# A change to a kernel

A Trainium2 kernel in Tile for eight cores. Each change is traced through the code before it is run; then its result is given, and at the end why.

## The inputs

From the reference program:

~~~python
kernel_name = 'mk_decoder_postln_d1_seqx_r8_822bce'
~~~

The reference program's inputs, by name, type and shape, before any split over the cores:

~~~text
x: bfloat16 [4, 256, 256]
ctx_1024: bfloat16 [4, 256, 128]
L0_attn_wq: bfloat16 [256, 256]
L0_attn_wk: bfloat16 [256, 64]
L0_attn_wv: bfloat16 [256, 64]
L0_attn_wo: bfloat16 [256, 256]
L0_xattn_Wq: bfloat16 [128, 128]
L0_xattn_bq: bfloat16 [128]
L0_xattn_Wk: bfloat16 [128, 128]
L0_xattn_bk: bfloat16 [128]
L0_ffn_Wr: bfloat16 [8, 256]
L0_ffn_Wg: bfloat16 [8, 176, 256]
L0_ffn_Wu: bfloat16 [8, 176, 256]
L0_ffn_Wd: bfloat16 [8, 256, 176]
L0_ffn_Wsg: bfloat16 [352, 256]
L0_ffn_Wsu: bfloat16 [352, 256]
L0_ffn_Wsd: bfloat16 [256, 352]
~~~

## The kernel

This version passes the check below.

~~~python
import numpy as np
import concourse.bass as bass
from concourse import mybir
F32 = mybir.dt.float32
BF = mybir.dt.bfloat16
FH = mybir.dt.float16
ALU = mybir.AluOpType
ACTF = mybir.ActivationFunctionType
AX = mybir.AxisListType
ALL = ("core_a", "core_b", "hbm")
PAIR = ("core_a", "core_b")
def input_shard_spec():
    return {
        "x": (PAIR, None, None),
        "ctx_1024": (PAIR, None, None),
        "L0_ffn_Wg": (ALL, None, None),
        "L0_ffn_Wu": (ALL, None, None),
        "L0_ffn_Wd": (ALL, None, None),
        "L0_ffn_Wsg": (ALL, None),
        "L0_ffn_Wsu": (ALL, None),
        "L0_ffn_Wsd": (None, ALL),
    }
def _constants():
    ident = np.eye(128, dtype=np.float32)
    bf_bits = (ident.view(np.uint32) >> 16).astype(np.uint16)
    fh_bits = ident.astype(np.float16).view(np.uint16)
    rmask = np.zeros((128, 4), np.float32)
    p = np.arange(128)
    rmask[p, (p // 8) % 4] = 1.0
    rm_bits = (rmask.view(np.uint32) >> 16).astype(np.uint16)
    masks = _masks().transpose(1, 0, 2).reshape(128, 256)
    return np.concatenate([bf_bits, rm_bits, masks, fh_bits], axis=1)
def _masks():
    out = np.zeros((2, 128, 2, 64), np.float32)
    key, i = np.arange(128)[:, None], np.arange(64)[None, :]
    for h in range(2):
        out[h, :, 0] = key <= 64 * h + i
        out[h, :, 1] = 128 + key <= 64 * (3 - h) + i
    return (out.view(np.uint32) >> 16).astype(np.uint16).reshape(2, 128, 128)
def kernel(tc, ins, outs):
    nc = tc.nc
    with (
        tc.sbuf_pool(name="sb", bufs=1) as sb,
        tc.psum_pool(name="ps", bufs=1) as ps,
        tc.manual_schedule(),
    ):
        _body(tc, nc, sb, ps, ins, outs[0])
def _body(tc, nc, sb, ps, ins, out):
    pid = nc.vector.partition_id()
    half = pid % 2
    cst_d = nc.inline_tensor(_constants(), name="cst")
    def big():
        return ps.tile([128, 2, 512], F32, name="big", bufs=2)
    def pa(shape, dt=F32):
        return ps.tile(shape, dt, name="pa", bufs=2)
    def rot(shape, dt=F32):
        return ps.tile(shape, dt, name="rot", bufs=2)
    cst = sb.tile([128, 516], mybir.dt.uint16, name="cst")
    idb = cst[:, 0:128].bitcast(BF)
    rmask = cst[:, 128:132].bitcast(BF)
    mtab = cst[:, 132:388].bitcast(BF).rearrange("p (h n) -> p h n", h=2)
    idh = cst[:, 388:516].bitcast(FH)
    xn = sb.tile([128, 2, 256], BF, name="xn")
    wk = sb.tile([128, 2, 64], BF, name="wk")
    wq = sb.tile([128, 2, 256], BF, name="wq")
    wv = sb.tile([128, 2, 64], BF, name="wv")
    gun = sb.tile([110, 2, 2, 256], BF, name="gun")
    dn = sb.tile([128, 2, 2, 110], BF, name="dn")
    ctx = sb.tile([128, 2, 128], BF, name="ctx")
    xw = sb.tile([128, 2, 128], BF, name="xw")
    xb = sb.tile([128, 2], BF, name="xb")
    wo = sb.tile([128, 2, 256], BF, name="wo")
    wr = sb.tile([8, 256], BF, name="wr")
    nc.sync.dma_start(out=cst[:, 0:132], in_=cst_d[:, 0:132])
    nc.scalar.dma_start(out=xn[:], in_=ins["x"][0].rearrange("(t p) d -> p t d", p=128))
    nc.sync.dma_start(out=wk[:], in_=ins["L0_attn_wk"][:, :].rearrange("(c p) n -> p c n", p=128))
    nc.scalar.dma_start(out=wq[:], in_=ins["L0_attn_wq"][:, :].rearrange("(c p) n -> p c n", p=128))
    nc.sync.dma_start(out=ctx[:], in_=ins["ctx_1024"][0].rearrange("(t p) c -> p t c", p=128))
    nc.scalar.preload_act_table(ACTF.Exp)
    nc.sync.dma_start(out=xw[:, 0], in_=ins["L0_xattn_Wq"][:, :])
    nc.sync.dma_start(out=xw[:, 1], in_=ins["L0_xattn_Wk"][:, :])
    nc.sync.dma_start(out=cst[:, 132:516], in_=cst_d[:, 132:516])
    for u, (we, ws) in enumerate((("L0_ffn_Wg", "L0_ffn_Wsg"), ("L0_ffn_Wu", "L0_ffn_Wsu"))):
        nc.sync.dma_start(out=gun[0:88, u], in_=ins[we][0].rearrange("(j p) d -> p j d", p=88))
        nc.gpsimd.dma_start(out=gun[88:110, u], in_=ins[ws][:, :].rearrange("(j p) d -> p j d", p=22))
    nc.gpsimd.dma_start(out=xb[:, 0:1], in_=ins["L0_xattn_bq"][:].unsqueeze(1))
    nc.gpsimd.dma_start(out=xb[:, 1:2], in_=ins["L0_xattn_bk"][:].unsqueeze(1))
    nc.sync.dma_start(out=wv[:], in_=ins["L0_attn_wv"][:, :].rearrange("(c p) n -> p c n", p=128))
    for c in range(2):
        nc.sync.dma_start(out=dn[:, c, :, 0:88], in_=ins["L0_ffn_Wd"][0, c * 128:(c + 1) * 128, :].rearrange("p (j f) -> p j f", j=2))
        nc.gpsimd.dma_start(out=dn[:, c, :, 88:110], in_=ins["L0_ffn_Wsd"][c * 128:(c + 1) * 128, :].rearrange("p (j f) -> p j f", j=2))
    for s in range(2):
        nc.sync.dma_start(out=wo[64 * s:64 * s + 64], in_=ins["L0_attn_wo"][128 * s:128 * s + 128, :].rearrange("(c p) n -> p c n", p=64))
    nc.gpsimd.dma_start(out=wr[:], in_=ins["L0_ffn_Wr"][:, :])
    vaug = sb.tile([128, 2, 8, 9], BF, name="vaug")
    p0 = sb.tile([128, 8, 4, 128], BF, name="p0")
    p1 = sb.tile([128, 8, 4, 128], BF, name="p1")
    jk = sb.tile([128, 512], BF, name="jk")
    nc.vector.memset(jk[:], 0.0)
    mhalf = sb.tile([128, 1], F32, name="mhalf")
    nc.vector.memset(mhalf[:], -0.5)
    nc.vector.memset(vaug[:], 1.0)
    nc.vector.memset(p1[:, :, :, 0:64], 0.0)
    def warm(dst, n):
        for _ in range(n):
            nc.tensor.matmul(dst, lhsT=jk[:, 0:128], rhs=jk[:], start=True, stop=True)
    xT = sb.tile([128, 2, 256], BF, name="xT")
    xTq = sb.tile([128, 2, 128], BF, name="xTq")
    warm(big()[:, 0], 4)
    xt_ps = [pa([128, 256], BF) for _ in range(2)]
    for c in range(2):
        for t in range(2):
            nc.tensor.transpose(xt_ps[c][:, t * 128:(t + 1) * 128], xn[:, t, c * 128:(c + 1) * 128], idb)
    wkd = sb.tile([128, 2, 8, 4, 8], BF, name="wkd")
    rmf = sb.tile([128, 4, 128], BF, name="rmf")
    msk = sb.tile([128, 2, 64], BF, name="msk")
    nc.vector.tensor_copy(rmf[:], rmask.unsqueeze(2).to_broadcast([128, 4, 128]))
    for c in range(2):
        nc.vector.tensor_copy(wkd[:, c], wk[:, c].rearrange("p (g d) -> p g d", d=8).unsqueeze(2).to_broadcast([128, 8, 4, 8]))
    nc.scalar.copy(xT[:, 0], xt_ps[0][:])
    nc.vector.tensor_copy(xT[:, 1], xt_ps[1][:])
    nc.vector.tensor_copy(xTq[:, :, 0:64], xT[:, :, bass.ds(half * 64, 64)])
    nc.vector.tensor_copy(xTq[:, :, 64:128], xT[:, :, bass.ds(192 - half * 64, 64)])
    kT = sb.tile([128, 2, 256], BF, name="kT")
    qT = sb.tile([128, 2, 128], BF, name="qT")
    qx = sb.tile([128, 2, 4, 128], BF, name="qx")
    k_ps = [rot([128, 256]) for _ in range(2)]
    q_ps = [big() for _ in range(2)]
    for t in range(2):
        for c in range(2):
            nc.tensor.matmul(k_ps[t][:], lhsT=wkd[:, c, 4 * t:4 * t + 4].rearrange("p g r d -> p (g r d)"), rhs=xT[:, c], start=c == 0, stop=c == 1)
        for c in range(2):
            nc.tensor.matmul(q_ps[t][:, 0, 0:128], lhsT=wq[:, c, t * 128:(t + 1) * 128], rhs=xTq[:, c], start=c == 0, stop=c == 1)
        nc.scalar.copy(kT[:, t], k_ps[t][:])
        nc.vector.tensor_copy(qT[:, t], q_ps[t][:, 0, 0:128])
        nc.vector.tensor_tensor(qx[:, t], qT[:, t:t + 1].to_broadcast([128, 4, 128]), rmf[:], ALU.mult)
    scale = 1.0 / np.sqrt(8.0)
    def s0(ga):
        s = big()
        for i in range(2):
            g = ga + i
            t, b = g // 4, 32 * (g % 4)
            nc.tensor.matmul(s[:, i], lhsT=kT[b:b + 32, t, 0:128], rhs=qx[b:b + 32, t].rearrange("p r q -> p (r q)"), start=True, stop=True)
        return s
    def e0(s, ga):
        nc.scalar.activation(p0[:, ga:ga + 2].rearrange("p g r q -> p (g r q)"), s[:].rearrange("p g n -> p (g n)"), ACTF.Exp, scale=scale)
    def m0(ga):
        dst = p0[:, ga:ga + 2, :, 0:64].rearrange("p g r q -> p (g r) q")
        nc.vector.tensor_tensor(dst, dst, msk[:, 0:1].to_broadcast([128, 8, 64]), ALU.mult)
    def s1(ga):
        s = big()
        for i in range(2):
            for t in range(2):
                b = 32 * ((ga + i) % 4)
                nc.tensor.matmul(s[:, i, t * 256:(t + 1) * 256], lhsT=kT[b:b + 32, t, 128:256], rhs=qx[b:b + 32, t, :, 64:128], start=True, stop=True)
        return s
    def e1(s, ga, i):
        dst = p1[:, ga + i:ga + i + 5:4, :, 64:128]
        nc.scalar.activation(dst, s[:, i].rearrange("p (t r q) -> p t r q", t=2, r=4), ACTF.Exp, scale=scale)
    def m1(ga, i, eng):
        for t in range(2):
            g = ga + i + 4 * t
            eng.tensor_tensor(p1[:, g, :, 64:128], p1[:, g, :, 64:128], msk[:, 1:2].to_broadcast([128, 4, 64]), ALU.mult)
    po = {}
    begun = set()
    def pv(g, kt):
        c = (g % 4) // 2
        src = p1 if kt else p0
        for r in range(4):
            slot = ((g // 4) * 2 + g % 2) * 4 + r
            nc.tensor.matmul(po[c][:, slot, :], lhsT=src[:, g, r, :], rhs=vaug[:, kt, g, :], start=c not in begun, stop=True, skip_group_check=True)
            begun.add(c)
    sA = s0(0)
    e0(sA, 0)
    ct_ps = rot([128, 4, 128], BF)
    for t in range(2):
        nc.tensor.transpose(ct_ps[:, t], ctx[:, t], idb)
    for t in range(2):
        nc.tensor.transpose(ct_ps[:, 2 + t], xw[:, t], idb)
    cT = sb.tile([128, 4, 128], BF, name="cT")
    nc.vector.tensor_copy(cT[:], ct_ps[:])
    sB = s0(4)
    e0(sB, 4)
    qk = sb.tile([128, 2, 256], F32, name="qk")
    qk_ps = [rot([128, 256]), pa([128, 256])]
    nc.vector.tensor_copy(msk[:].rearrange("p s q -> p (s q)"), mtab[:, bass.ds(half, 1)].rearrange("p o n -> p (o n)"))
    for i in range(2):
        nc.tensor.matmul(qk_ps[i][:], lhsT=cT[:, 2 + i], rhs=cT[:, 0:2].rearrange("p t n -> p (t n)"), start=True, stop=True)
        nc.vector.tensor_scalar(qk[:, i], qk_ps[i][:], xb[:, i:i + 1], None, ALU.add)
    wmg = sb.tile([128, 880], BF, name="wmg")
    wmd = sb.tile([110, 512], BF, name="wmd")
    wag = sb.tile([128, 8, 880], BF, name="wag")
    wad = sb.tile([110, 8, 512], BF, name="wad")
    gu_ps = pa([128, 2, 2, 2, 110], BF)
    for c in range(2):
        for u in range(2):
            for j in range(2):
                nc.tensor.transpose(gu_ps[:, c, u, j], gun[:, u, j, c * 128:(c + 1) * 128], idb[0:110, 0:110])
    nc.vector.tensor_copy(wmg[:], gu_ps[:].rearrange("p c u j f -> p (c u j f)"))
    sC = s1(0)
    e1(sC, 0, 0)
    e1(sC, 0, 1)
    en_ps = rot([128, 2, 256])
    for m in range(2):
        nc.tensor.matmul(en_ps[:, m], lhsT=qk[:, 0, m * 128:(m + 1) * 128], rhs=qk[:, 1], start=True, stop=True)
    sD = s0(2)
    e0(sD, 2)
    nmax = sb.tile([128, 2], F32, name="nmax")
    nc.vector.tensor_reduce(nmax[:], en_ps[:], AX.X, ALU.max, negate=True)
    ex = sb.tile([128, 2, 256], F32, name="ex")
    esum = sb.tile([128, 2], F32, name="esum")
    att = sb.tile([128, 2, 256], FH, name="att")
    for m in range(2):
        nc.scalar.activation(ex[:, m], en_ps[:, m], ACTF.Exp, bias=nmax[:, m:m + 1], accum_out=esum[:, m:m + 1])
    v_ps = rot([128, 2, 64])
    for t in range(2):
        for c in range(2):
            nc.tensor.matmul(v_ps[:, t], lhsT=xT[:, c, t * 128:(t + 1) * 128], rhs=wv[:, c], start=c == 0, stop=c == 1)
    nc.vector.tensor_copy(vaug[:, :, :, 0:8], v_ps[:].rearrange("p t (g d) -> p t g d", d=8))
    m0(0)
    m0(4)
    d_ps = pa([110, 2, 256], BF)
    for j in range(2):
        for c in range(2):
            nc.tensor.transpose(d_ps[:, j, c * 128:(c + 1) * 128], dn[:, c, j], idb)
    nc.vector.tensor_copy(wmd[:], d_ps[:].rearrange("p j d -> p (j d)"))
    with tc.collective(replica_groups=[list(range(8))], shared_outs=[wag[:], wad[:]], sems=2) as cc:
        inc = cc.remote_dma_broadcast_einops(wag[:], wmg[:], remote_sem=cc.sems[0], repeat="R p f -> S p R f")
        cc.wait_inc(cc.sems[0], inc, acquire=[wag[:]])
        cen = sb.tile([128, 2, 256], FH, name="cen")
        nc.gpsimd.memset(cen[:], -1.0 / 256)
        for t in range(2):
            nc.gpsimd.tensor_tensor(cen[:, t, t * 128:(t + 1) * 128], cen[:, t, t * 128:(t + 1) * 128], idh, ALU.add)
        inc = cc.remote_dma_broadcast_einops(wad[:], wmd[:], remote_sem=cc.sems[1], repeat="R p f -> S p R f")
        cc.wait_inc(cc.sems[1], inc, acquire=[wad[:]])
    wg_all = wag[:].rearrange("p r (c u j f) -> p r c u j f", c=2, u=2, j=2)
    wd_all = wad[:].rearrange("p r (j d) -> p r j d", j=2)
    m1(0, 0, nc.gpsimd)
    m1(0, 1, nc.gpsimd)
    sE = s0(6)
    e0(sE, 6)
    woT = sb.tile([128, 2, 256], BF, name="woT")
    wot_ps = rot([128, 2, 256], BF)
    for d in range(2):
        for c in range(2):
            nc.tensor.transpose(wot_ps[:, d, c * 128:(c + 1) * 128], wo[:, c, d * 128:(d + 1) * 128], idb)
    erec = sb.tile([128, 2], F32, name="erec")
    nc.vector.reciprocal(erec[:], esum[:])
    for m in range(2):
        nc.vector.tensor_scalar(att[:, m], ex[:, m], erec[:, m:m + 1], None, ALU.mult)
    nc.vector.tensor_copy(woT[:], wot_ps[:])
    po[0] = pa([128, 16, 9])
    po[1] = pa([128, 16, 9])
    for g in (0, 1, 4, 5):
        pv(g, 0)
    attc = sb.tile([128, 2, 256], FH, name="attc")
    at_ps = [rot([128, 256]) for _ in range(2)]
    for n in range(2):
        nc.tensor.matmul(at_ps[n][:], lhsT=idh, rhs=cen[:, n], start=True, stop=False)
        for m in range(2):
            nc.tensor.matmul(at_ps[n][:], lhsT=att[:, m, n * 128:(n + 1) * 128], rhs=cen[:, m], start=False, stop=m == 1)
    m0(2)
    sF = s1(2)
    e1(sF, 2, 0)
    e1(sF, 2, 1)
    nc.scalar.preload_act_table(ACTF.Silu)
    for n in range(2):
        nc.vector.tensor_copy(attc[:, n], at_ps[n][:])
    for g in (0, 4, 1, 5):
        pv(g, 1)
    m2_ps = rot([128, 2, 256])
    for c in range(2):
        for d in range(2):
            nc.tensor.matmul(m2_ps[:, c], lhsT=woT[:, d, c * 128:(c + 1) * 128], rhs=attc[:, d], start=d == 0, stop=d == 1)
    m0(6)
    y = sb.tile([128, 2, 16, 8], FH, name="y")
    rec = sb.tile([128, 2, 16], F32, name="rec")
    yT = sb.tile([128, 2, 128], FH, name="yT")
    m2 = sb.tile([128, 2, 256], FH, name="m2")
    def norm(c):
        nc.vector.reciprocal(rec[:, c], po[c][:, :, 8])
        nc.vector.tensor_tensor(y[:, c], po[c][:, :, 0:8], rec[:, c].unsqueeze(2).to_broadcast([128, 16, 8]), ALU.mult)
    def ytr(c):
        yt_ps = pa([128, 128], FH)
        nc.tensor.transpose(yt_ps[:], y[:, c].rearrange("p h d -> p (h d)"), idh)
        return yt_ps
    norm(0)
    nc.vector.tensor_copy(m2[:], m2_ps[:])
    m1(2, 0, nc.vector)
    m1(2, 1, nc.vector)
    for g in (2, 3, 6, 7):
        pv(g, 0)
    r2t_ps = rot([128, 2, 128])
    for m in range(2):
        for c in range(2):
            nc.tensor.matmul(r2t_ps[:, m], lhsT=attc[:, c, m * 128:(m + 1) * 128], rhs=xTq[:, c], start=m + c == 0, stop=False, skip_group_check=True)
    r12_ps = rot([128, 2, 256])
    for c in range(2):
        nc.tensor.matmul(r12_ps[:, 1], lhsT=xTq[:, c], rhs=attc[:, c], start=c == 0, stop=False, skip_group_check=True)
        nc.tensor.matmul(r12_ps[:, 0, c * 128:(c + 1) * 128], lhsT=xTq[:, c], rhs=idb, start=False, stop=False, skip_group_check=True)
    yt0 = ytr(0)
    nc.scalar.copy(yT[:, 0], yt0[:])
    for g in (2, 6, 3, 7):
        pv(g, 1)
    norm(1)
    def rmm(c):
        last = c == 1
        for m in range(2):
            nc.tensor.matmul(r2t_ps[:, m], lhsT=m2[:, c, m * 128:(m + 1) * 128], rhs=yT[:, c], start=False, stop=last, skip_group_check=True)
        nc.tensor.matmul(r12_ps[:, 0], lhsT=yT[:, c], rhs=wo[:, c], start=False, stop=last, skip_group_check=True)
        nc.tensor.matmul(r12_ps[:, 1], lhsT=yT[:, c], rhs=m2[:, c], start=False, stop=last, skip_group_check=True)
    rmm(0)
    yt1 = ytr(1)
    nc.vector.tensor_copy(yT[:, 1], yt1[:])
    rmm(1)
    wrT = sb.tile([128, 2, 8], BF, name="wrT")
    wrt_ps = pa([128, 2, 8], BF)
    for c in range(2):
        nc.tensor.transpose(wrt_ps[:, c], wr[:, c * 128:(c + 1) * 128], idb[0:8, 0:8])
    x2T = sb.tile([128, 2, 128], FH, name="x2T")
    nc.vector.tensor_copy(x2T[:].rearrange("p c q -> p (c q)"), r2t_ps[:].rearrange("p c q -> p (c q)"))
    nc.vector.tensor_copy(wrT[:], wrt_ps[:])
    sq = sb.tile([128, 256], BF, name="sq")
    var2 = sb.tile([128, 1], F32, name="var2")
    st = sb.tile([128, 6], F32, name="st")
    mv = sb.tile([128, 2], F32, name="mv")
    v2 = sb.tile([128, 1], F32, name="v2")
    e1v = sb.tile([128, 1], F32, name="e1v")
    rstd = sb.tile([128, 1], F32, name="rstd")
    nc.vector.bn_stats(st[:], r12_ps[:, 0])
    nc.scalar.activation(sq[:], r12_ps[:, 1], ACTF.Square, scale=1.0 / 16, accum_out=var2[:])
    nc.vector.bn_aggr(mv[:], st[:])
    nc.vector.tensor_scalar(e1v[:], mv[:, 1:2], 1e-5, 1e-5, ALU.add, ALU.mult)
    nc.gpsimd.tensor_tensor(v2[:], var2[:], e1v[:], ALU.add)
    nc.gpsimd.tensor_tensor(rstd[:], v2[:], mhalf[:], ALU.pow)
    sg = sb.tile([128, 10, 176], BF, name="sg")
    hh = sb.tile([128, 8, 2, 110], BF, name="hh")
    hrj = hh[:].rearrange("p r j f -> p (r j) f")
    x2 = sb.tile([128, 256], FH, name="x2")
    wts = sb.tile([128, 8], F32, name="wts")
    def gate(s, i, e):
        if e < 8:
            for c in range(2):
                nc.tensor.matmul(s[:, i, 0:352], lhsT=x2T[:, c], rhs=wg_all[:, e, c, :, :, 0:88], start=c == 0, stop=c == 1)
        else:
            for u in range(2):
                for c in range(2):
                    nc.tensor.matmul(s[:, i, 176 * u:176 * u + 176], lhsT=x2T[:, c], rhs=wg_all[:, 4 * (e - 8):4 * (e - 8) + 4, c, u, :, 88:110],
                                     start=c == 0, stop=c == 1)
    def act(s, n):
        nc.scalar.activation(sg[:, 2 * n:2 * n + 2], s[:, :, 0:176], ACTF.Silu, scale=rstd[:])
    def glu(s, n, pair):
        for i, e in enumerate(pair):
            if e < 8:
                nc.vector.scalar_tensor_tensor(hh[:, e, :, 0:88], sg[:, 2 * n + i].rearrange("p (j f) -> p j f", j=2), wts[:, e:e + 1],
                                               s[:, i, 176:352].rearrange("p (j f) -> p j f", j=2), ALU.mult, ALU.mult)
            else:
                nc.vector.scalar_tensor_tensor(hrj[:, 8 * (e - 8):8 * (e - 8) + 8, 88:110], sg[:, 2 * n + i].rearrange("p (j f) -> p j f", f=22), rstd[:],
                                               s[:, i, 176:352].rearrange("p (j f) -> p j f", f=22), ALU.mult, ALU.mult)
    hts = {}
    def tr(r0):
        ht_ps = rot([110, 4, 128], BF)
        for i in range(2):
            for j in range(2):
                nc.tensor.transpose(ht_ps[:, 2 * i + j], hh[:, r0 + i, j], idb)
        hts[r0] = ht_ps
    hT = sb.tile([110, 8, 2, 128], BF, name="hT")
    def cp(r0, eng):
        eng(hT[:, r0:r0 + 2].rearrange("p r j q -> p (r j) q"), hts[r0][:])
    def down(r0):
        for i in range(2):
            for j in range(2):
                nc.tensor.matmul(dn_ps[:], lhsT=hT[:, r0 + i, j], rhs=wd_all[:, r0 + i, j], start=False, stop=(r0 + i == 7 and j == 1))
    pairs = ((8, 9), (0, 1), (2, 3), (4, 5), (6, 7))
    ss = {}
    def gates(n):
        ss[n] = big()
        for i, e in enumerate(pairs[n]):
            gate(ss[n], i, e)
    gates(0)
    lg_ps = pa([128, 8])
    for c in range(2):
        nc.tensor.matmul(lg_ps[:], lhsT=x2T[:, c], rhs=wrT[:, c], start=c == 0, stop=c == 1)
    gates(1)
    top = sb.tile([128, 8], F32, name="top")
    nc.vector.max(top[:], lg_ps[:])
    dif = sb.tile([128, 8], F32, name="dif")
    nc.vector.tensor_scalar(dif[:], lg_ps[:], top[:, 0:1], 0.5, ALU.subtract, ALU.mult)
    sel = sb.tile([128, 8], F32, name="sel")
    nc.vector.tensor_scalar(sel[:], lg_ps[:], top[:, 1:2], None, ALU.is_ge)
    th = sb.tile([128, 8], F32, name="th")
    nc.scalar.activation(th[:], dif[:], ACTF.Tanh, scale=rstd[:])
    act(ss[0], 0)
    selr = sb.tile([128, 8], F32, name="selr")
    nc.vector.tensor_scalar(selr[:], sel[:], rstd[:], None, ALU.mult)
    den = sb.tile([128, 8], F32, name="den")
    nc.vector.tensor_scalar(den[:], th[:], -1.0, 1.0, ALU.mult, ALU.add)
    nc.vector.reciprocal(den[:], den[:])
    ee = sb.tile([128, 8], F32, name="ee")
    ssum = sb.tile([128, 1], F32, name="ssum")
    nc.vector.scalar_tensor_tensor(ee[:], th[:], 1.0, den[:], ALU.add, ALU.mult, accum_out=ssum[:])
    nc.vector.reciprocal(ssum[:], ssum[:])
    nc.vector.scalar_tensor_tensor(wts[:], ee[:], ssum[:], selr[:], ALU.mult, ALU.mult)
    glu(ss[0], 0, pairs[0])
    act(ss[1], 1)
    glu(ss[1], 1, pairs[1])
    nc.scalar.activation(x2[:], r12_ps[:, 1], ACTF.Copy, scale=rstd[:])
    dn_ps = pa([128, 256])
    for n in range(2, 5):
        gates(n)
        act(ss[n], n)
        if n == 2:
            nc.tensor.matmul(dn_ps[:], lhsT=idh, rhs=x2[:], start=True, stop=False)
        tr(2 * n - 4)
        glu(ss[n], n, pairs[n])
        cp(2 * n - 4, nc.scalar.copy)
        if n > 2:
            down(2 * n - 6)
    tr(6)
    down(4)
    cp(6, nc.vector.tensor_copy)
    down(6)
    st3 = sb.tile([128, 6], F32, name="st3")
    mv3 = sb.tile([128, 2], F32, name="mv3")
    nc.vector.bn_stats(st3[:], dn_ps[:])
    nc.vector.bn_aggr(mv3[:], st3[:])
    v3 = sb.tile([128, 1], F32, name="v3")
    rs3 = sb.tile([128, 1], F32, name="rs3")
    nc.gpsimd.tensor_scalar(v3[:], mv3[:, 1:2], 1e-5, None, ALU.add)
    nc.gpsimd.tensor_tensor(rs3[:], v3[:], mhalf[:], ALU.pow)
    res = sb.tile([128, 256], BF, name="res")
    nc.vector.tensor_scalar(res[:], dn_ps[:], mv3[:, 0:1], rs3[:], ALU.subtract, ALU.mult)
    every = sb.tile([128, 8, 256], BF, name="every")
    with tc.collective(replica_groups=[list(range(8))], shared_outs=[every[:]], sems=1) as cc:
        (recv,) = cc.sems
        inc = cc.remote_dma_broadcast_einops(every[:], res[:], remote_sem=recv, repeat="R p f -> S p R f")
        cc.wait_inc(recv, inc, acquire=[every[:]])
    ev = every[:].rearrange("p (b h) d -> p b h d", h=2)
    nc.scalar.dma_start(out=out[:, 64:192, :].rearrange("b p d -> p b d"), in_=ev[:, :, 1])
    ob = out[:, :, :].rearrange("b (k p) d -> p b k d", p=64)
    nc.sync.dma_start(out=ob[:, :, 0], in_=ev[0:64, :, 0])
    nc.sync.dma_start(out=ob[:, :, 3], in_=ev[64:128, :, 0])
~~~

## The check

Each version is built for the chip and then run in the instruction-level simulator with its race detector on. The run must end, and the outputs must be finite and agree with the reference within bounds. A version can fail by a data race, a semaphore race, a deadlock, NaN or inf, wrong values, a read of memory that it has not written, or a refusal by the build. The simulator fills memory that was never written with NaN and refuses most reads of bytes that still belong to an earlier tile. Tile gives a tile its slot at its first write; tiles of one tag take their slots in the order in which the code first writes them, while other ready work may be reordered; a deadlock over slots is found when the kernel is built.

## Change 1, to the kernel above

~~~diff
--- before.py
+++ after.py
@@ -1,6 +1,12 @@
 import numpy as np
 import concourse.bass as bass
 from concourse import mybir
+from concourse.libnrt import (
+    TRN2_NUM_CORES_PER_NODE,
+    PhysicalAddress,
+    get_dma_mask_from_physical,
+    logical_to_physical_core_id,
+)
 F32 = mybir.dt.float32
 BF = mybir.dt.bfloat16
 FH = mybir.dt.float16
@@ -9,6 +15,17 @@
 AX = mybir.AxisListType
 ALL = ("core_a", "core_b", "hbm")
 PAIR = ("core_a", "core_b")
+def _chip(logical, node):
+    first = logical - logical % 8
+    return [logical_to_physical_core_id(first + r, node, trn_type="TRN2") for r in range(8)], logical % 8
+def _gather_plan():
+    node = range(TRN2_NUM_CORES_PER_NODE)
+    alike = [logical_to_physical_core_id(k, 0, trn_type="TRN2") for k in node] == [logical_to_physical_core_id(k, 1, trn_type="TRN2") for k in node]
+    return TRN2_NUM_CORES_PER_NODE * (1 if alike else 4)
+def _route(arm):
+    cores, rank = _chip(arm.logical, arm.node_id_4)
+    masks = [get_dma_mask_from_physical(core, cores[0]) for core in cores]
+    return rank, PhysicalAddress.from_phys(cores[0]), masks[rank], sum(bin(m).count("1") for m in masks)
 def input_shard_spec():
     return {
         "x": (PAIR, None, None),
@@ -431,10 +448,14 @@
     res = sb.tile([128, 256], BF, name="res")
     nc.vector.tensor_scalar(res[:], dn_ps[:], mv3[:, 0:1], rs3[:], ALU.subtract, ALU.mult)
     every = sb.tile([128, 8, 256], BF, name="every")
+    arms = _gather_plan()
     with tc.collective(replica_groups=[list(range(8))], shared_outs=[every[:]], sems=1) as cc:
         (recv,) = cc.sems
-        inc = cc.remote_dma_broadcast_einops(every[:], res[:], remote_sem=recv, repeat="R p f -> S p R f")
-        cc.wait_inc(recv, inc, acquire=[every[:]])
+        for arm in tc.SwitchCoreId([mybir.EngineType.Pool], n=arms):
+            rank, dst, mask, total = _route(arm)
+            cc.remote_dma(every[:, rank], res[:], remote_sem=recv, pid=dst.pnc, routing_id=dst.rid, dma_engine_mask=mask)
+            if rank == 0:
+                cc.wait_inc(recv, total, acquire=[every[:]])
     ev = every[:].rearrange("p (b h) d -> p b h d", h=2)
     nc.scalar.dma_start(out=out[:, 64:192, :].rearrange("b p d -> p b d"), in_=ev[:, :, 1])
     ob = out[:, :, :].rearrange("b (k p) d -> p b k d", p=64)
~~~

### Trace

1. The diff, hunk by hunk.
 - Imports: four names from `concourse.libnrt`; no buffer touched.
 - Helpers: `_chip`, `_gather_plan` and `_route` are Python run at build time. They produce `rank`, a destination address, an engine mask and a bit total.
 - Tail: `arms = _gather_plan()`. The one `remote_dma_broadcast_einops` into `every[:]` is replaced by a Pool switch. Each arm issues one `cc.remote_dma(every[:, rank], res[:], ...)`, and `cc.wait_inc` is issued only under `if rank == 0`. Touched: `every` [128, 8, 256] bf16, `res` [128, 256] bf16 and semaphore `recv`. No PSUM, pool tag or size changes.

2. Helper arithmetic. The hierarchy in the Trainium skill's overview page gives 16 chips per node and 8 cores per chip, so 128 cores per node. `_gather_plan` therefore returns 128 if the core maps of nodes 0 and 1 agree, and 512 otherwise. For `logical = 0`, `first = 0` and rank is 0; for 5, `first = 0` and rank is 5; for 127, `first = 120` and rank is 7. Every arm stays on its own chip, and ranks run 0 to 7. The index `every[:, rank]` is in bounds and its shape [128, 256] matches `res[:]`. This part closes on shapes.

3. Operand legality. `remote_dma` moves bf16 SBUF to bf16 SBUF with no cast and no PSUM. The source row is 512 bytes per partition, and the destination for rank r begins at byte 512·r of `every`. Eight senders fill bytes 0 to 4095 with no overlap. No two remote writes hit the same bytes on core 0.

4. Does the source have its data? `nc.vector.tensor_scalar(res[:], dn_ps[:], ...)` writes all 128 × 256 elements before the collective. Every arm reads the same `res`, and on any one core only one arm executes. Tile tracks the read inside the switch after the vector write, so the dependency precedes Pool's DMA. That question closes on the full write of `res`.

5. Semaphore count on rank 0. `masks = [get_dma_mask_from_physical(core, cores[0]) for core in cores]` has eight entries, and `total` is the sum of their set bits. Each sender r uses `masks[rank]`, the same entry counted in that sum. If four bits are set in each, total is 32 and the eight senders provide 32. The DMA page of the Trainium skill states that each participating engine's last descriptor posts a strongly ordered increment after its data. What this remote call adds to `recv` per set bit is outside the printed lines, so no fault can be asserted. The wait asks for all eight senders together, so increments from different senders cannot meet a partial wait.

6. Could rank 0 wait forever? Every rank, 0 included, runs the unconditional `cc.remote_dma` before the conditional wait. Rank 0's own send targets itself through `cores[0]`. No sender waits on anything that rank 0 produces after its wait. No cycle appears in the printed lines.

7. Who receives on ranks 1 to 7? In every arm, `dst` is `PhysicalAddress.from_phys(cores[0])`. Trips by hand:
 - rank 0 sends to rank 0, slot 0;
 - rank 1 sends to rank 0, slot 1;
 - rank 4 sends to rank 0, slot 4;
 - rank 7 sends to rank 0, slot 7.
 So rank 0 gets eight slots, and ranks 1 to 7 get none. In the old text the broadcast's `repeat="R p f -> S p R f"` delivered a slot from each core to each core, and each core waited.

8. Does any other line write `every` on ranks 1 to 7? Its first mention is `every = sb.tile([128, 8, 256], BF, name="every")`. No memset, copy or local DMA targets it. Its name is its own in a `bufs=1` pool, so no prior generation of that tag supplies bytes either. Being listed in `shared_outs` and `acquire` declares ownership and order; it stores nothing.

9. Do those cores read it? After the switch, three DMAs stand outside any condition: `nc.scalar.dma_start(out=out[:, 64:192, :]...)` from `ev[:, :, 1]`, and two `nc.sync.dma_start` calls from `ev[0:64, :, 0]` and `ev[64:128, :, 0]`. Only Pool is named in `SwitchCoreId([mybir.EngineType.Pool], n=arms)`, so SP and Activation run these on all eight cores. With `ev` viewed as b = 4, h = 2, the reads cover slots 1, 3, 5, 7 in full and slots 0, 2, 4, 6 in both partition halves. That is all of `every`: 128 × 4096 bytes. On rank 3, for example, none of these bytes was produced.

10. Is this a race instead? On ranks 1 to 7 no remote or local write into `every` exists, so nothing conflicts with the unawaited read. On rank 0 the wait for `total` with `acquire=[every[:]]` precedes the reads. The missing wait elsewhere is harmless as ordering; the missing data is not. Whether the simulator names the unwritten bytes at the DMA or reports the NaN they carry into `out` is the remaining ambiguity. The cause is the same.

11. Could the outputs of ranks 1 to 7 be ignored? The code prints no output selection; the stores to `out` run on every core. The destination choice looks deliberate, and a harness that inspects only rank 0 and tolerates unwritten DMA sources would see right values. That possibility limits the certainty, but the stated check counts a read of unwritten memory as a failure.

12. Weighing. Shapes, slots, source data and the rank-0 wait close. The fault met first is certain on every schedule: seven cores copy an `every` that nobody wrote. The forecast is a read of never-written memory, with NaN in an output as the nearest alternative symptom.

Verdict before the run: it reads memory that it has not written, or goes out of bounds (chance of passing: 32 in 100).

### Result

The version read memory that it had not written, or went out of bounds.

~~~text
concourse.bass_interp.WorkerFailure: Worker process crashed during simulation: 2 (exit code 1), 3 (exit code 1), 4 (exit code 1), 5 (exit code 1), 6 (exit code 1), 7 (exit code 1), 8 (exit code 1)
Worker 2 raised RuntimeError: Attempt to read data for sbuf tensor every_566 (id: 76) accessed memory that's uninitialized
(The other workers' errors are in this exception's `raised`, and on stderr.)
~~~

## Trying a fix

Steps 7 to 9 found this. The message's `every_566` is `every`. Workers 2 to 8, counted from 1, are ranks 1 to 7, the cores that `cores[0]` leaves empty. All eight run the stores, so the arms must deliver and await all slots on every core.

~~~diff
--- before.py
+++ after.py
@@ -25,6 +25,7 @@
 def _route(arm):
     cores, rank = _chip(arm.logical, arm.node_id_4)
-    masks = [get_dma_mask_from_physical(core, cores[0]) for core in cores]
-    return rank, PhysicalAddress.from_phys(cores[0]), masks[rank], sum(bin(m).count("1") for m in masks)
+    hops = [(PhysicalAddress.from_phys(core), get_dma_mask_from_physical(cores[rank], core)) for core in cores]
+    arriving = [get_dma_mask_from_physical(core, cores[rank]) for core in cores]
+    return rank, hops, sum(bin(m).count("1") for m in arriving)
 def input_shard_spec():
     return {
@@ -453,8 +454,8 @@
         (recv,) = cc.sems
         for arm in tc.SwitchCoreId([mybir.EngineType.Pool], n=arms):
-            rank, dst, mask, total = _route(arm)
-            cc.remote_dma(every[:, rank], res[:], remote_sem=recv, pid=dst.pnc, routing_id=dst.rid, dma_engine_mask=mask)
-            if rank == 0:
-                cc.wait_inc(recv, total, acquire=[every[:]])
+            rank, hops, total = _route(arm)
+            for dst, mask in hops:
+                cc.remote_dma(every[:, rank], res[:], remote_sem=recv, pid=dst.pnc, routing_id=dst.rid, dma_engine_mask=mask)
+            cc.wait_inc(recv, total, acquire=[every[:]])
     ev = every[:].rearrange("p (b h) d -> p b h d", h=2)
     nc.scalar.dma_start(out=out[:, 64:192, :].rearrange("b p d -> p b d"), in_=ev[:, :, 1])
~~~

Each sender now fills its slot on all eight cores, and each receiver announces the set bits of the eight masks aimed at it, so the stores find complete, awaited data. The slots stay disjoint. The new risk is the count: masks for the added destinations might have unequal bit counts over arms, or increments might not match set bits. Eight sends per arm also enlarge the switch. The message prints no complaint about the original rank 0 count, but that does not show the count right. Chance of passing: 76 in 100.

The patched version passed the check.

The run confirms that the patched version reads only written bytes of `every`, and that the counts from `hops` and `arriving` agree; it was not run on a chip. The fault is cured. Given up is the single destination: 64 sends replace eight, though the switch and explicit routes stay. "the arms must deliver and await all slots on every core" is too strong: confining the three stores to rank 0 is another place, untried, which could serve only if the outputs of ranks 1 to 7 are not compared.

## Why change 1 failed

The check's rule decides: a DMA's read of an SBUF tile that nothing wrote fails, on whichever core it happens. `cc.wait_inc(recv, total, acquire=[every[:]])` does not help, since it stores nothing and holds no engine; it makes later reads of `every` wait for an announced count. In the arms of ranks 1 to 7 that announce none, the join pads the count up to rank 0's, so the stores go ahead there. Which of the three came first is not given. Before the change, the broadcast delivered every slot to each core, and each core's reads waited for it.

On a chip (not run) ranks 1 to 7 of the failing version would store leftover SBUF bytes to `out`, while rank 0's result is unaffected.

The trace in hindsight. Steps 7 to 9 decided it. Step 10 is right that there is no race, but its "unawaited read" and "missing wait elsewhere" on ranks 1 to 7 are false: the reads stand after the join and wait there too, for a count that the join itself pads up. Step 5 rested on an unprinted mask and increment count; the patched version, which sums masks in the same way for each receiver, passed, and that supports the count. The result settles step 10's doubt: the refusal came at the read, not as NaN in an output. Step 11's doubt is half settled: unwritten DMA sources are not tolerated, but whether the outputs of ranks 1 to 7 are compared stays open, since the patched version gives every core its data.

To carry over. When a broadcast to all cores becomes a send to one core, check on each remaining core who writes the receive buffer before reads that stay outside the rank condition.
